# A change to a kernel

A Trainium2 kernel in raw Bass. Each change is traced through the code before it is run; then its result is given, and at the end why.

## The inputs

From the reference program:

~~~python
kernel_name = 'mk_xattn_ffn_d2_seqx_r4_8e1316'
~~~

The reference program's inputs, by name, type and shape:

~~~text
x: float32 [16, 112, 256]
ctx_1024: float32 [16, 375, 256]
mask_1x1xSxS2_ff0: float32 [1, 1, 112, 375]
mask_BxS_bk1: bool [16, 112]
L0_xattn_wq: float32 [256, 256]
L0_xattn_wk: float32 [256, 256]
L0_xattn_wv: float32 [256, 256]
L0_xattn_wo: float32 [256, 256]
L0_ffn_wr: float32 [8, 256]
L0_ffn_w1: float32 [8, 256, 1024]
L0_ffn_b1: float32 [8, 1024]
L0_ffn_w2: float32 [8, 1024, 256]
L0_ffn_b2: float32 [8, 256]
L1_ffn_gate_w: float32 [256, 8]
L1_ffn_w1: float32 [8, 256, 1024]
L1_ffn_w2: float32 [8, 1024, 256]
L1_ffn_w3: float32 [8, 256, 1024]
~~~

## The kernel

This version passes the check below. Parts that the changes do not touch are left out, as marked.

~~~python
from contextlib import ExitStack
import concourse.bass as bass
from concourse import mybir
F32 = mybir.dt.float32
F32R = mybir.dt.float32r
I32 = mybir.dt.int32
U8 = mybir.dt.uint8
ALU = mybir.AluOpType
ACT = mybir.ActivationFunctionType
AX = mybir.AxisListType
B, S, D, KEYS = 16, 112, 256, 375
H, HD = 16, 16
E, F = 8, 1024
T = B * S
N = B * H
CAP = 560
NARROW = 448
HALF = 280
ROWS = E * CAP
DUMP = ROWS
CAPX = T
ROWS2 = E * CAPX
RW, RW_ID = 268, 264
KC = 125
KP = 376
NEG_BIG = 1.0e9
EPS = 1e-5
# ... lines 28 to 38 stand in the diff
class Banks:
    def __init__(self):
        self.n, self.at, self.freed = [0, 0], {}, [None, None]
    def use(self, key, freed_by):
        bank = (self.n[0] + self.n[1]) % 2
        self.at[key] = bank, self.n[bank]
        self.n[bank] += 1
        before, self.freed[bank] = self.freed[bank], freed_by
        return bank, before
def build_kernel(nc, x, ctx_n, ctx_t, mask, bmask, wq, wk, wv, wo, wrt, w1, b1, w2, b2, gw, v1, v2, v3, const, out):
    top = ExitStack()
    with top:
        def sb(name, shape, dt=F32, at=top):
            return at.enter_context(nc.sbuf_tensor(name, shape, dt))
        def sem(name):
            return top.enter_context(nc.semaphore(name))
        def sems(name, n):
            return [sem(f"{name}{i}") for i in range(n)]
        ps = top.enter_context(nc.psum_tensor("ps", [128, 8, 512], F32))
        k_d = nc.dram_tensor("k_scratch", [2, 2, 2 * 128, KP], F32)
        q_d = nc.dram_tensor("q_scratch", [2, 2, 2 * 128, 2 * S], F32)
        xg_d = nc.dram_tensor("xg_scratch", [ROWS, D], F32)
        y_d = nc.dram_tensor("y_scratch", [ROWS + 128, D], F32)
        xg2_d = nc.dram_tensor("xg2_scratch", [ROWS2 + 128, RW], F32)
        cst = sb("cst", [128, C_N])
        XF = sb("X", [128, B, D])
        XNF = sb("XN", [128, B, RW])
        X, XN = XF[0:S], XNF[0:S]
        lg = sb("lg", [S, B, E])
        st6 = sb("st6", [S, 8, 6])
        st2 = sb("st2", [S, 8, 2])
        rs = sb("rs", [S, 8])
        epsm = sb("epsm", [S, 2])
        XT = sb("XT", [128, 3, 2, S])
        wrs = sb("wrs", [128, 2, E])
        gws = sb("gws", [128, 2, E])
        bms = sb("bms", [S, B], U8)
        posc = sb("posc", [S, B])
        zero = sb("zero", [128, 1, RW])
        R = {n: sb("r_" + n, [S, B, E]) for n in ("a", "m", "l2", "pg", "keep")}
        R2 = {n: sb("r2_" + n, [S, 2, B, E]) for n in ("sel", "w", "x")}
        mx, gate, tq = (sb(n, [S, 2, B, 1]) for n in ("mx", "gate", "tq"))
        dest = sb("dest", [S, 2, B], I32)
        msum = sb("msum", [S, 6, E])
        fl = sb("fl", [1, 2, E], I32)
        toki = sb("toki", [S, B], I32)
        ident = cst[:, C_ID:C_ID + 128]
        ov = {n: sb("o_" + n, [128, *shape], dt) for n, shape, dt in (
            ("n", [E], F32), ("i", [E, NI], F32), ("nb", [E], F32), ("end", [E], F32), ("st", [E], F32),
            ("b", [E], F32), ("c", [E], F32), ("cur", [NJ, E], F32), ("t", [NJ, E], F32), ("row", [NJ], F32),
            ("lim", [NJ], F32), ("ex", [NJ], F32), ("rowi", [NJ], I32), ("exi", [NJ], I32), ("flag", [NJ], I32))}
        WG = sb("WG", [128, NSTG, 1024])
        WH = [sb(f"WH{n}", [128, 1024], F32R) for n in range(NR0)]
        WL = [sb(f"WL{n}", [128, 1024], F32R) for n in range(NR0)]
        B1 = sb("B1", [128, E, 8])
        A = ExitStack()
        wst = WG[:, 0:3, 0:512].rearrange("p i (k n) -> p i k n", k=2)
        wqh, wql, wkh, wkl, wvh, wvl = (sb("w_" + n, [128, 2, D], F32R, at=A) for n in ("qh", "ql", "kh", "kl", "vh", "vl"))
        wos = sb("wos", [128, 2, D], at=A)
        negm = sb("negm", [S, KEYS], at=A)
        CT = sb("CT", [128, 2, 2, KP], at=A)
        CH = sb("CH", [128, 2, KP], F32R, at=A)
        CL = sb("CL", [128, 2, KP], F32R, at=A)
        XH = sb("XH", [128, 2, 2, S], F32R, at=A)
        XL = sb("XL", [128, 2, 2, S], F32R, at=A)
# ... lines 104 to 110 stand in the diff
        MN = sb("MN", [S, 4], at=A)
        PP = sb("PP", [S, 4, KEYS], at=A)
        PT = sb("PT", [KC, NPT, 3 * S], at=A)
        OR = sb("OR", [128, 2 * S], at=A)
        A.close()
        G = ExitStack()
        WH += [sb(f"WH{n}", [128, 1024], F32R, at=G) for n in range(NR0, NR)]
        WL += [sb(f"WL{n}", [128, 1024], F32R, at=G) for n in range(NR0, NR)]
        B2 = sb("B2", [S, 2, D], at=G)
        def expert_buffers(n):
            at = ExitStack()
            made = [sb(f"{name}{n}", shape, dt, at=at) for name, shape, dt in (
                ("XG", [S, 2, 5, RW], F32), ("XGH", [128, 2, CAP], F32R), ("XGL", [128, 2, CAP], F32R),
                ("HTH", [128, 8, CAP], F32R), ("HTL", [128, 8, CAP], F32R), ("GT", [128, 3, HALF], F32),
                ("YY", [S, 3, D], F32))]
            at.close()
            return made
        ebufs = [expert_buffers(0)]
        Cx = ExitStack()
        gth = sb("gth", [S, NG, D], at=Cx)
        XT3 = sb("XT3", [128, 2, 2, S], at=Cx)
        CT2 = sb("CT2", [128, 4, 2, KEYS], at=Cx)
        CN = sb("CN", [KC, 4, 3, D], at=Cx)
        NS2 = sb("NS2", [S, 2, KEYS], at=Cx)
        MN2 = sb("MN2", [S, 4], at=Cx)
        SM2 = sb("SM2", [S, 4], at=Cx)
        RC2 = sb("RC2", [S, 4], at=Cx)
        PP2 = sb("PP2", [S, 2, KEYS], at=Cx)
        PT2 = sb("PT2", [KC, 2, 3 * S], at=Cx)
        Cx.close()
        ebufs.append(expert_buffers(1))
        G.close()
        W2O, XO, YO = XF[:, 0:8, :], XNF[:, 0, :], XNF[:, 1, 0:D]
        XOT, GO = (XNF[:, n, 0:w].rearrange("p (k s) -> p k s", k=2) for n, w in ((2, 256), (3, 2 * E)))
        HO = XNF[:, 4:8, 0:256].rearrange("p a (b s) -> p a b s", b=2)
        WAF, WBF = (v.rearrange("p a b -> p (a b)")[:, 0:2048] for v in (XF[:, 8:16, :], XNF[:, 8:16, :]))
        WA, WB = (v.rearrange("p (k f) -> p k f", k=2) for v in (WAF, WBF))
        out2 = out.rearrange("b s d -> (b s) d")
        d_cst, d_x0, d_x1, d_mask, d_small, d_wo = (sem("d_" + n) for n in ("cst", "x0", "x1", "mask", "small", "wo"))
        d_wqkv, d_ct = sems("d_wqkv", 3), sems("d_ct", 2)
        d_z, d_z2 = sem("d_z"), sem("d_z2")
        d_stg = sems("d_stg", NSTG)
        mfull = sems("mfull", 2)
        setup, tok = sem("setup"), sem("tok")
        w_hi, w_lo, negm_done = sem("w_hi"), sem("w_lo"), sem("negm_done")
# ... lines 156 to 162 stand in the diff
        var2, rs2, xn2, xt2, lg2 = (sem(n) for n in ("var2", "rs2", "xn2", "xt2", "lg2"))
        rv, r_pg, r_sel, r_ms, r_dif, r_exp, r_dest, r_gate, r_fl = (sem(n) for n in (
            "rv", "r_pg", "r_sel", "r_ms", "r_dif", "r_exp", "r_dest", "r_gate", "r_fl"))
        d_sc = sems("d_sc", 8)
        d_xg, d_b2 = sems("d_xg", 2), sem("d_b2")
        xgh, xgl, h_mm, g_act, hh, hl_dve, hl_pool, y_mm, y_out = ([sem(f"{n}_{l}") for l in (0, 1)] for n in (
            "xgh", "xgl", "h_mm", "g_act", "hh", "hl_dve", "hl_pool", "y_mm", "y_out"))
        g_mul = sem("g_mul")
        d_yo, d_add = sems("d_yo", 3), sems("d_add", 3)
        d_ga, d_c2, d_cn, d_o = sems("d_ga", 4), sems("d_c2", 4), sems("d_cn", 4), sem("d_o")
        comb1, comb2, var3, rs3, xn3, xt3, sc3, min3, exp3, rc3, pt3, cp3, pv3 = (sem(n) for n in (
            "comb1", "comb2", "var3", "rs3", "xn3", "xt3", "sc3", "min3", "exp3", "rc3", "pt3", "cp3", "pv3"))
        res3, var4, rs4, xn4, xt4, lg4 = (sem(n) for n in ("res3", "var4", "rs4", "xn4", "xt4", "lg4"))
        q1_sel, q1_ms, q1_x, q1_exp, q1_dest = (sem(n) for n in ("q1_sel", "q1_ms", "q1_x", "q1_exp", "q1_dest"))
        o_n, o_flag = sem("o_n"), sem("o_flag")
        d_ow = sems("d_ow", 5)
        o_xt, o_mm, o_g, o_h, o_h2, o_y = (sem(n) for n in ("o_xt", "o_mm", "o_g", "o_h", "o_h2", "o_y"))
        class Chain:
            n, eps = 0, 0
        banks = Banks()
        def wl_of(n):
            return (wl_pool, n // 4 + 1) if n % 4 == 3 else (wl_dve, n // 4 * 3 + n % 4 + 1)
        def ring_free(n):
            m = n - NR
            if m < 4 * E:
                return (h_mm[0], 16 * (m // 4 + 1)) if m % 4 < 2 else (y_mm[0], 5 * (m // 4 + 1))
            m -= 4 * E
            return (h_mm[1], 32 * (m // 6 + 1)) if m % 6 < 4 else (y_mm[1], 5 * (m // 6 + 1))
        def row_done(layer, n):
            return (d_yo, d_add)[layer][n % 3], 16 * (n // 3 + 1)
        def stacked(slots, n):
            return slots[n % 2], STACKED * (n // 2 + 1)
        def hl_of(gi):
            return gi // 2 + 1, (gi + 1) // 2
        chunk_src = []
        for ex in range(E):
            chunk_src += [w1[ex, k * 128:(k + 1) * 128, :] for k in range(2)]
            chunk_src += [w2[ex, k * 512:(k + 1) * 512, :].rearrange("(k p) f -> p k f", p=128) for k in range(2)]
        for ex in range(E):
            for v in (v1, v3):
                chunk_src += [v[ex, k * 128:(k + 1) * 128, :] for k in range(2)]
            chunk_src += [v2[ex, k * 512:(k + 1) * 512, :].rearrange("(k p) f -> p k f", p=128) for k in range(2)]
        def chunk(c):
            return WH[c % NR], WL[c % NR]
        def batch_order():
            return [divmod(n, H) for n in range(N + 3 * H)]
        def ends_chunk(b):
            return next((i for i, (b0, nb) in enumerate(CHUNKS0) if b0 + nb - 1 == b), None)
        def ends_chunk1(b):
            return next((i for i, (b0, nb) in enumerate(CHUNKS1) if b0 + nb - 1 == b), None)
        flat = lambda v: v.rearrange("p b e -> p (b e)")
        def three(out_ap, pairs, e):
            steps = [(l[i], r[j]) for l, r in pairs for i, j in ((0, 0), (0, 1), (1, 0))]
            for n, (l, r) in enumerate(steps):
                m = e.matmul(out_ap, l, r, start=n == 0, stop=n == len(steps) - 1)
            return m
        def pe_bank(e, key, *freed_by):
            bk, before = banks.use(key, freed_by)
            if before:
                e.wait_ge(*before)
            return 6 + bk
        def full(bk):
            return mfull[bk - 6]
        def pe_x_transposes(e, src, bk):
            for k in range(2):
                t = e.transpose(ps[:, bk, k * S:(k + 1) * S], src[:, k * 128:(k + 1) * 128], ident[0:S, 0:S])
            return t
        def pe_router(e, w, j, bk):
            for k in range(2):
                t = e.matmul(ps[0:S, bk, 0:E], XT[:, j, k, :], w[:, k, :], start=k == 0, stop=k == 1)
            return t
        def pe_counts(e, c, b0, nb, bk, ms_sem):
            last = nb == 1 and c == 0
            t = e.matmul(ps[0:S, bk, 0:nb * E], cst[0:S, C_TRI:C_TRI + S], flat(R["m"][:, b0:b0 + nb, :]), start=True, stop=last)
            ones = cst[0:S, C_ONE:C_ONE + S]
            for h in range(nb - 1):
                t = e.matmul(ps[0:S, bk, (h + 1) * E:nb * E], ones,
                             R["m"][:, b0 + h:b0 + h + 1, :].broadcast_to([S, nb - 1 - h, E]), start=False, stop=h == nb - 2 and c == 0)
            if c:
                e.wait_ge(ms_sem, c)
                t = e.matmul(ps[0:S, bk, 0:nb * E], ones, msum[:, c - 1:c, :].broadcast_to([S, nb, E]), start=False, stop=True)
            return t
        def pe_attention0(e):
            def project_x(b):
                bk = pe_bank(e, ("xt", b), xl_done, b + 1)
                e.wait_ge(xn1, b + 1)
                if b == 0:
                    e.wait_ge(d_cst, 16)
                pe_x_transposes(e, XN[:, b, :], bk).then_inc(full(bk), 1)
            def project_q(p):
                bk = pe_bank(e, ("q", p), ql_done, p + 1)
                if p == 0:
                    e.wait_ge(w_lo, 2)
                e.wait_ge(xl_done, 2 * p + 2)
                xh, xl = (v.rearrange("p k b s -> p k (b s)") for v in (XH[:], XL[:]))
                for g in range(2):
                    m = three(ps[:, bk, g * 2 * S:(g + 1) * 2 * S],
                              [((wqh[:, k, g * 128:(g + 1) * 128], wql[:, k, g * 128:(g + 1) * 128]), (xh[:, k, :], xl[:, k, :]))
                               for k in range(2)], e)
                m.then_inc(full(bk), 1)
            def project_k(b, g):
                bk = pe_bank(e, ("k", b, g), kl_done, 2 * b + g + 1)
                if b == 0:
                    e.wait_ge(w_lo, 1)
                e.wait_ge(cl_done, b + 1)
                three(ps[:, bk, 0:KP], [((wkh[:, k, g * 128:(g + 1) * 128], wkl[:, k, g * 128:(g + 1) * 128]),
                                         (CH[:, k, :], CL[:, k, :])) for k in range(2)], e).then_inc(full(bk), 1)
            def project_v(b, c):
                bk = pe_bank(e, ("v", b, c), v_done, 3 * b + c + 1)
                if b == 0:
                    e.wait_ge(w_lo, 3)
                three(ps[0:KC, bk, 0:D], [((CH[:, k, c * KC:(c + 1) * KC], CL[:, k, c * KC:(c + 1) * KC]),
                                           (wvh[:, k, :], wvl[:, k, :])) for k in range(2)], e).then_inc(full(bk), 1)
            def project_out(b):
                bk = pe_bank(e, ("wo", b), xadd_done, b + 1)
                if b == 0:
                    e.wait_ge(d_wo, 16)
                e.wait_ge(orm_done, b + 1)
                for g in range(2):
                    m = e.matmul(ps[0:S, bk, 0:D], OR[:, g * S:(g + 1) * S], wos[:, g, :], start=g == 0, stop=g == 1)
                m.then_inc(full(bk), 1)
            def route_x(b):
                bk = pe_bank(e, ("x2", b), xt2, b + 1)
                e.wait_ge(xn2, b + 1)
                pe_x_transposes(e, XN[:, b, :], bk).then_inc(full(bk), 1)
            def route_logits(b):
                bk = pe_bank(e, ("rl", b), lg2, b + 1)
                if b == 0:
                    e.wait_ge(d_small, 64)
                e.wait_ge(xt2, b + 1)
                pe_router(e, wrs, b % 3, bk).then_inc(full(bk), 1)
            def route_counts(c):
                bk = pe_bank(e, ("cs", c), r_pg, c + 1)
                e.wait_ge(r_sel, c + 1)
# ... lines 297 to 310 stand in the diff
                if n >= 2:
                    e.wait_ge(cp_done, n - 1)
                for c in range(3):
                    t = e.transpose(ps[0:KC, 3 + n % 2, c * S:(c + 1) * S], PP[:, n % 4, c * KC:(c + 1) * KC], ident[0:S, 0:S])
                t.then_inc(pt_done, 1)
            def heads_values(n0, part):
                b, i0 = divmod(n0, H)
                g = i0 // 8
                if part == 0:
                    e.wait_ge(cp_done, n0 + 8)
                    e.wait_ge(v_done, 3 * b + 3)
                    if b and g == 0:
                        e.wait_ge(orm_done, b)
                o = (2 * part + g) * S
                for c in range(3):
                    for up in range(2):
                        for m in range(4):
                            n = n0 + 2 * m + up
                            v = (VV[:, b % 2, c, 4 * g + m].rearrange("p a d -> p (a d)"), cst[0:KC, C_SUM:C_SUM + 48])[part]
                            t = e.matmul(ps[32 * m:32 * m + 32, 5, o:o + S], v[:, 16 * up:16 * up + 32], PT[:, n % NPT, c * S:(c + 1) * S],
                                         start=c == 0 and up == 0, stop=c == 2 and up == 1)
                if part == 1:
                    t.then_inc(pv_done, 1)
            for g in range(2):
                project_k(0, g)
            for b in range(2):
                project_x(b)
            project_q(0)
            for c in range(3):
                project_v(0, c)
            for b, h in batch_order():
                n = b * H + h
                if 0 <= n - 3 < N:
                    head_transposes(n - 3)
                if n < N:
                    head_scores(n)
                if 0 <= n - 12 < N and n % 8 == 4:
                    heads_values(n - 12, 0)
                if 0 <= n - 14 < N and n % 8 == 6:
                    heads_values(n - 14, 1)
                if b + 1 < B:
                    if h in (1, 3):
                        project_k(b + 1, (h - 1) // 2)
                    if h in (5, 8, 10):
                        project_v(b + 1, (5, 8, 10).index(h))
                if b % 2 == 0 and b + 2 < B:
                    if h in (7, 9):
                        project_x(b + 2 + (h - 7) // 2)
                    if h == 13:
                        project_q(b // 2 + 1)
                if 1 <= b <= B:
                    if h == 9:
                        project_out(b - 1)
                    if h == 13:
                        route_x(b - 1)
                    if h == 15:
                        route_logits(b - 1)
                if b >= 2 and h == 9 and ends_chunk(b - 2) is not None:
                    route_counts(ends_chunk(b - 2))
        def pe_flags(e, layer):
            bk = pe_bank(e, ("fl", layer), r_fl, layer + 1)
            c = (len(CHUNKS0), len(CHUNKS1))[layer]
            e.wait_ge((r_ms, q1_ms)[layer], c)
            e.matmul(ps[0:1, bk, 0:E], cst[0:S, C_ONE:C_ONE + 1], msum[:, c - 1, :], start=True, stop=True).then_inc(full(bk), 1)
        def pe_experts(e, layer, between=None):
            base, per, mats = (0, 4, 1) if layer == 0 else (4 * E, 6, 2)
            XG, XGH, XGL, HTH, HTL, GT, YY = ebufs[layer]
            def transposes(ex, c0):
                u, n = ex % 2, min(2, 5 - c0)
                bk = pe_bank(e, ("g", layer, ex, c0), xgl[layer], 3 * ex + c0 // 2 + 1)
                e.wait_ge(d_xg[u], 16 * (ex // 2 + 1) + 16 * 4 * layer)
                for c in range(c0, c0 + n):
                    for k in range(2):
                        o = (c - c0) * S + k * n * S
                        t = e.transpose(ps[:, bk, o:o + S], XG[:, u, c, k * 128:(k + 1) * 128], ident[0:S, 0:S])
                t.then_inc(full(bk), 1)
            def hidden(ex, hf, width):
                cols = slice(hf * HALF, hf * HALF + width)
                for f in range(8):
                    for w in range(mats):
# ... lines 391 to 550 left out
        def act_weights_hi(e, n):
            e.wait_ge(d_stg[n % NSTG], 16 * (n // NSTG + 1))
            if n >= NR:
                e.wait_ge(*ring_free(n))
            elif n >= NR0:
                e.wait_ge(lg2, B)
            e.activation(WH[n % NR][:], WG[:, n % NSTG, :], ACT.Copy).then_inc(wh_done, 1)
        def act_attention0(e):
# ... lines 559 to 571 left out
            def q_hi(p):
                bk = ready(e, ("q", p))
                if p:
                    e.wait_ge(d_qw, 16 * p)
                e.activation(QH, ps[:, bk, 0:4 * S].rearrange("p (g s) -> p g s", g=2), ACT.Copy, scale=-0.25).then_inc(qh_done, 1)
            def k_hi(b, g):
                bk = ready(e, ("k", b, g))
                if b:
                    e.wait_ge(d_kw, 16 * b)
                e.activation(KH[:, g, :], ps[:, bk, 0:KP], ACT.Copy).then_inc(kh_done, 1)
# ... lines 582 to 620 left out
            for b, h in batch_order():
                n = b * H + h
# ... lines 623 to 645 left out
                if 8 <= b < 8 + NR0 and h == 13:
                    act_weights_hi(e, b - 8)
        def act_experts(e, layer, between=None):
# ... lines 649 to 670 left out
            if layer == 0:
                e.wait_ge(d_small, 64)
                for n in range(NR0, NR - 2):
# ... lines 674 to 740 left out
        def dve_weights_lo(e, n):
            e.wait_ge(wh_done, n + 1)
            e.tensor_tensor(WL[n % NR][:], WG[:, n % NSTG, :], WH[n % NR][:], ALU.subtract).then_inc(wl_dve, 1)
# ... lines 744 to 927 left out
        def dve_attention0(e):
# ... lines 929 to 949 left out
            def k_lo(b, g):
                bk = 6 + banks.at["k", b, g][0]
                e.wait_ge(kh_done, 2 * b + g + 1)
                e.tensor_tensor(KL[:, g, :], ps[:, bk, 0:KP], KH[:, g, :], ALU.subtract).then_inc(kl_done, 1)
# ... lines 954 to 984 left out
            for b, h in batch_order():
                n = b * H + h
# ... lines 987 to 1013 left out
                if 8 <= b < 8 + NR0 and h == 14:
# ... lines 1015 to 1018 left out
        def dve_experts(e, layer, between=None):
# ... lines 1020 to 1061 left out
            if layer == 0:
                for n in range(NR0, NR - 2):
# ... lines 1064 to 1131 left out
        def dve_overflow_table(e):
# ... lines 1133 to 1138 left out
            dve_tt(e, ov["i"][:], ov["n"][:].unsqueeze(2).broadcast_to([128, E, NI]),
                   cst[:, C_I:C_I + NI].unsqueeze(1).broadcast_to([128, E, NI]), ALU.is_gt)
            dve_red(e, ov["nb"][:].unsqueeze(2), ov["i"][:], ALU.add)
            e.wait_ge(rv, Chain.n)
            e.tensor_copy(ov["end"][:], ov["nb"][:]).then_inc(rv, 1)
            Chain.n += 1
            for ex in range(1, E):
                dve_tt(e, ov["end"][:, ex:ex + 1], ov["end"][:, ex:ex + 1], ov["end"][:, ex - 1:ex], ALU.add)
            dve_tt(e, ov["st"][:], ov["end"][:], ov["nb"][:], ALU.subtract)
            dve_tt(e, ov["cur"][:], cjb, je(ov["st"][:]), ALU.is_ge)
            dve_tt(e, ov["t"][:], cjb, je(ov["end"][:]), ALU.is_ge)
            dve_tt(e, ov["cur"][:], ov["cur"][:], ov["t"][:], ALU.subtract)
            dve_red(e, ov["ex"][:].unsqueeze(2), ov["t"][:], ALU.add)
            dve_ts(e, ov["ex"][:], ov["ex"][:], float(E - 1), 128.0, ALU.min, ALU.mult)
            dve_ts(e, ov["exi"][:], ov["ex"][:], cst[:, C_P:C_P + 1], None, ALU.add)
            dve_ts(e, ov["b"][:], ov["st"][:], -128.0, None, ALU.mult)
            dve_tt(e, ov["c"][:], ov["n"][:], ov["b"][:], ALU.subtract)
            dve_tt(e, ov["b"][:], ov["b"][:], cst[:, C_CAP2:C_CAP2 + E], ALU.add)
            for dst, v in (("row", "b"), ("lim", "c")):
                dve_tt(e, ov["t"][:], ov["cur"][:], je(ov[v][:]), ALU.mult)
                dve_red(e, ov[dst][:].unsqueeze(2), ov["t"][:], ALU.add)
            dve_ts(e, ov["t"][:, :, 0], cj, 128.0, cst[:, C_P:C_P + 1], ALU.mult, ALU.add)
            dve_ts(e, ov["t"][:, :, 0], ov["t"][:, :, 0], float(CAP), None, ALU.add)
            dve_tt(e, ov["lim"][:], ov["t"][:, :, 0], ov["lim"][:], ALU.is_lt)
            dve_tt(e, ov["row"][:], ov["row"][:], ov["t"][:, :, 0], ALU.add)
            dve_ts(e, ov["row"][:], ov["row"][:], -float(ROWS2), None, ALU.add)
            dve_tt(e, ov["row"][:], ov["row"][:], ov["lim"][:], ALU.mult)
            dve_ts(e, ov["rowi"][:], ov["row"][:], float(ROWS2), None, ALU.add)
            e.wait_ge(rv, Chain.n)
            e.tensor_scalar(ov["flag"][:], cj, ov["end"][:, E - 1:E], None, ALU.is_lt).then_inc(o_flag, 1)
        def dve_overflow(e, j):
            for o in range(8):
                n = 8 * j + o
                e.wait_ge(o_g, n + 1)
                h = HO[:, o // 2, o % 2, :]
                e.tensor_tensor(h, ps[:, o % 2 * 2 + 1, 0:128], h, ALU.mult).then_inc(o_h, 1)
            if j:
                e.wait_ge(o_y, j)
            e.wait_ge(d_ow[3], 16 * (j + 1))
            e.wait_ge(o_flag, 1)
            e.tensor_tensor(GO[:, 0, :], XO[:, D:D + E], ov["cur"][:, j, :], ALU.mult).then_inc(rv, 1)
            Chain.n += 1
            dve_red(e, GO[:, 1, 0:1], GO[:, 0, :], ALU.add)
            e.wait_ge(rv, Chain.n)
            e.wait_ge(o_h2, j + 1)
            if j:
                e.wait_ge(d_ow[4], 16 * j)
            e.tensor_scalar(YO, ps[:, 4, 0:D], GO[:, 1, 0:1], None, ALU.mult).then_inc(o_y, 1)
        def pool_weights_lo(e, n):
            e.wait_ge(wh_done, n + 1)
            e.tensor_tensor(WL[n % NR][:], WG[:, n % NSTG, :], WH[n % NR][:], ALU.subtract).then_inc(wl_pool, 1)
        def pool_rsqrt(e, i, n, var_sem, rs_sem):
            e.wait_ge(var_sem, n)
            if n > 2:
                e.wait_ge(rs_sem, n - 2)
            e.tensor_scalar(rs[:, i:i + 1], st2[:, i, 1:2], EPS, None, ALU.add).then_inc(eps, 1)
            Chain.eps += 1
            e.wait_ge(eps, Chain.eps)
            e.tensor_tensor(rs[:, i:i + 1], rs[:, i:i + 1], epsm[:, 1:2], ALU.pow).then_inc(rs_sem, 1)
        def pool_normed(e, i, b, rs_sem, xn_sem):
            e.wait_ge(rs_sem, b + 1)
            e.tensor_scalar(XN[:, b, 0:D], X[:, b, :], st2[:, i, 0:1], rs[:, i:i + 1], ALU.subtract, ALU.mult).then_inc(xn_sem, 1)
        def pool_scatter(e, layer, c):
            b0, nb = (CHUNKS0, CHUNKS1)[layer][c]
            dst, bound, wd, slots = ((xg_d, ROWS, D, d_sc), (xg2_d, ROWS2, RW, d_sc))[layer]
            e.wait_ge((r_dest, q1_dest)[layer], c + 1)
            if c == 0:
                if layer == 0:
                    e.wait_ge(d_z, 16 * (E + 2))
                else:
                    e.wait_ge(d_z2, 16 * E)
            for b in range(b0, b0 + nb):
                for d in range(2):
                    n = 2 * (B * layer + b) + d
                    if n >= 8:
                        e.wait_ge(slots[n % 8], 16 * (n // 8))
                    e.indirect_dma_start(
                        out=dst.ap()[0:bound, :], out_offset=bass.IndirectOffsetOnAxis(ap=dest[:, d, b:b + 1], axis=0),
                        in_=XN[:, b, 0:wd], in_offset=None, bounds_check=bound - 1, oob_is_err=False).then_inc(slots[n % 8], 16)
        def pool_attention0(e):
# ... lines 1219 to 1224 stand in the diff
            e.memset(XN[:, :, RW_ID:RW], 0.0).then_inc(tok, 1)
            e.iota(toki[:], [[S, B]], base=0, channel_multiplier=1).then_inc(tok, 1)
            e.wait_ge(tok, 2)
            e.tensor_copy(XN[:, :, RW_ID].bitcast(I32), toki[:]).then_inc(tok, 1)
            def context_lo(b):
                e.wait_ge(ch_done, b + 1)
                e.tensor_tensor(CL[:], CT[:, b % 2, :, :], CH[:], ALU.subtract).then_inc(cl_done, 1)
            context_lo(0)
            for b in range(2):
                pool_rsqrt(e, b, b + 1, var1, rs1)
                pool_normed(e, b, b, rs1, xn1)
            context_lo(1)
            for b, h in batch_order():
                if b + 2 < B:
                    if h == 12:
                        context_lo(b + 2)
                    if b % 2 == 0 and h in (2, 3):
                        pool_rsqrt(e, h - 2, b + h + 1, var1, rs1)
                        pool_normed(e, h - 2, b + h, rs1, xn1)
                if 1 <= b <= B and h == 11:
                    pool_rsqrt(e, 2 + (b - 1) % 2, b, var2, rs2)
                    pool_normed(e, 2 + (b - 1) % 2, b - 1, rs2, xn2)
                if b >= 3 and h == 0 and ends_chunk(b - 3) is not None:
                    pool_scatter(e, 0, ends_chunk(b - 3))
        def pool_experts(e, layer, between=None):
            base, per = (0, 4) if layer == 0 else (4 * E, 6)
            XG, XGH, XGL, HTH, HTL, GT, YY = ebufs[layer]
            def lo(n):
                if n % 4 == 3 and n < NCHUNK:
                    pool_weights_lo(e, n)
            def halves_lo(gi):
                ex, f = gi // 16, gi % 8
                cols = slice(gi // 8 % 2 * HALF, (gi // 8 % 2 + 1) * HALF)
                e.wait_ge(hh[layer], gi + 1)
                e.tensor_tensor(HTL[:, f, cols], GT[:, gi % 3, :], HTH[:, f, cols], ALU.subtract).then_inc(hl_pool[layer], 1)
            def rows_added(ex, c):
                n = 5 * ex + c
                e.wait_ge(y_out[1], n + 1)
                if c == 0:
                    if ex == 0:
                        e.wait_ge(d_o, 64)
                    for m in range(max(0, 5 * ex - 3), 5 * ex):
                        e.wait_ge(*row_done(1, m))
                    if ex == E - 1:
                        e.wait_ge(d_ow[4], 16)
                e.indirect_dma_start(
                    out=out2, out_offset=bass.IndirectOffsetOnAxis(ap=XG[:, ex % 2, c, RW_ID:RW_ID + 1].bitcast(I32), axis=0),
                    in_=YY[:, n % 3, :], in_offset=None, bounds_check=T - 1, oob_is_err=False,
                    compute_op=ALU.add).then_inc(d_add[n % 3], 16)
            if layer == 0:
                for n in range(NR0, NR - 2):
                    lo(n)
            for ex in range(E):
                for hf in range(2):
                    for f in range(8):
                        if f % 2:
                            halves_lo((ex * 2 + hf) * 8 + f)
                        if f == 5:
                            lo(base + per * ex + 8 + hf)
                for c in range(5):
                    if layer == 1:
                        rows_added(ex, c)
                    if c < per - 2:
                        lo(base + per * ex + 10 + c)
                if between and ex == E - 2:
                    between()
        def pool_attention1(e):
            def gathers(b):
                if b == 0:
                    e.wait_ge(d_z, 16 * (E + 2))
                    for n in range(5 * E - 3, 5 * E):
                        e.wait_ge(*row_done(0, n))
                for k in range(2):
                    n = 2 * b + k
                    if n >= NG:
                        e.wait_ge(comb2, (n - NG) // 2 + 1)
                    e.indirect_dma_start(out=gth[:, n % NG, :], out_offset=None, in_=y_d.ap()[:, :],
                                         in_offset=bass.IndirectOffsetOnAxis(ap=dest[:, k, b:b + 1], axis=0)).then_inc(d_ga[b % 4], 16)
            for t in range(B + 22):
                if 0 <= t < B:
                    gathers(t)
                if 0 <= t - 3 < B:
                    pool_rsqrt(e, 4 + (t - 3) % 2, t - 2, var3, rs3)
                if 0 <= t - 11 < B:
                    pool_rsqrt(e, 6 + (t - 11) % 2, t - 10, var4, rs4)
                if 0 <= t - 18 < B and ends_chunk1(t - 18) is not None:
                    pool_scatter(e, 1, ends_chunk1(t - 18))
        def pool_overflow_loads(e, j):
            if j == 0:
                e.wait_ge(o_flag, 1)
                e.wait_ge(d_o, 64)
                for i in range(8):
                    e.wait_ge(d_sc[i], 16 * 8)
                e.wait_ge(d_z, 16 * (E + 2))
            else:
                e.wait_ge(o_y, j)
                e.wait_ge(d_ow[4], 16 * j)
            rows = ov["exi"][:, j:j + 1]
            e.indirect_dma_start(out=WAF, out_offset=None, in_=v1.rearrange("e (p k) f -> (e p) (k f)", k=2),
                                 in_offset=bass.IndirectOffsetOnAxis(ap=rows, axis=0)).then_inc(d_ow[0], 16)
            e.indirect_dma_start(out=WBF, out_offset=None, in_=v3.rearrange("e (p k) f -> (e p) (k f)", k=2),
                                 in_offset=bass.IndirectOffsetOnAxis(ap=rows, axis=0)).then_inc(d_ow[1], 16)
            e.indirect_dma_start(out=W2O.rearrange("p k f -> p (k f)"), out_offset=None,
                                 in_=v2.rearrange("e (p k) f -> (e p) (k f)", k=8),
                                 in_offset=bass.IndirectOffsetOnAxis(ap=rows, axis=0)).then_inc(d_ow[2], 16)
            e.indirect_dma_start(out=XO, out_offset=None, in_=xg2_d.ap()[:, :],
                                 in_offset=bass.IndirectOffsetOnAxis(ap=ov["rowi"][:, j:j + 1], axis=0)).then_inc(d_ow[3], 16)
        def pool_overflow_add(e, j, before):
            e.wait_ge(o_y, j + 1)
            for m in before:
                e.wait_ge(*row_done(1, m))
            e.indirect_dma_start(
                out=out2, out_offset=bass.IndirectOffsetOnAxis(ap=XO[:, RW_ID:RW_ID + 1].bitcast(I32), axis=0),
                in_=YO, in_offset=None, bounds_check=T - 1, oob_is_err=False, compute_op=ALU.add).then_inc(d_ow[4], 16)
        def pool_overflow(e, j):
            pool_overflow_loads(e, j)
            pool_overflow_add(e, j, range(5 * E - 3, 5 * E))
            e.wait_ge(d_ow[4], 16 * (j + 1))
        def sp_chunk(e, n):
            if n >= NCHUNK:
                return
            if n < NSTG:
                e.wait_ge(w_lo, 3)
            else:
                e.wait_ge(*wl_of(n - NSTG))
            dst = WG[:, n % NSTG, :]
            if len(chunk_src[n].shape) == 3:
                dst = dst.rearrange("p (k f) -> p k f", k=4)
            e.dma_start(dst, chunk_src[n]).then_inc(d_stg[n % NSTG], 16)
        def sp_attention0(e):
            def context(b):
                if b >= 2:
                    e.wait_ge(cl_done, b - 1)
                e.dma_start(CT[:, b % 2, :, 0:KEYS], ctx_t[b].rearrange("(k p) n -> p k n", p=128)).then_inc(d_ct[b % 2], 16)
            def stack(dst, scratch, terms, landed):
                for up in range(2):
# ... lines 1361 to 1367 stand in the diff
                    e.wait_ge(*stacked(d_kst, b - 2))
                e.dma_start(k_d.ap()[b % 2].rearrange("t (g p) n -> p (t g) n", p=128),
# ... lines 1370 to 1375 stand in the diff
            def write_q(p):
                e.wait_ge(ql_done, p + 1)
                if p >= 2:
                    e.wait_ge(*stacked(d_qst, p - 2))
                e.dma_start(q_d.ap()[p % 2].rearrange("t (g p) n -> p (t g) n", p=128),
                            QHL[:].bitcast(F32).rearrange("p t g n -> p (t g) n")).then_inc(d_qw, 16)
            def stack_q(p):
                e.wait_ge(d_qw, 16 * (p + 1))
                if p >= 2:
                    e.wait_ge(qk_done, 2 * H * (p - 1))
                stack(QST[:, p % 2], q_d.ap()[p % 2], QTERMS, d_qst[p % 2])
            def cleared(dst, wd, pitch, ex):
                v = dst.ap()[ex * pitch:(ex + 1) * pitch, :].rearrange("(p c) d -> p c d", p=S)
                return e.dma_start(v, zero[0:S, :, 0:wd].broadcast_to([S, pitch // S, wd]))
            context(0)
            e.dma_start(wst[:, 0, :, :], wk.rearrange("(k p) n -> p k n", p=128)).then_inc(d_wqkv[0], 16)
            e.dma_start(X[:, 0:2, :], x[0:2].rearrange("b s d -> s b d")).then_inc(d_x0, 16)
            e.dma_start(cst[:], const).then_inc(d_cst, 16)
            for i, src in enumerate((wq, wv)):
                e.dma_start(wst[:, i + 1, :, :], src.rearrange("(k p) n -> p k n", p=128)).then_inc(d_wqkv[i + 1], 16)
            e.dma_start(negm[:], mask).then_inc(d_mask, 16)
            context(1)
            write_k(0)
            write_q(0)
            stack_k(0)
            stack_q(0)
            e.dma_start(X[:, 2:B, :], x[2:B].rearrange("b s d -> s b d")).then_inc(d_x1, 16)
            e.dma_start(wos[:], wo.rearrange("(g p) n -> p g n", p=128)).then_inc(d_wo, 16)
            e.dma_start(B1[:], b1).then_inc(d_small, 16)
            e.dma_start(wrs[:], wrt.rearrange("(k p) n -> p k n", p=128)).then_inc(d_small, 16)
            e.dma_start(gws[:], gw.rearrange("(k p) n -> p k n", p=128)).then_inc(d_small, 16)
            e.dma_start(bms[:], bmask).then_inc(d_small, 16)
            context(2)
            for n in range(NSTG):
                sp_chunk(e, n)
            e.wait_ge(setup, 5)
            e.dma_start(y_d.ap()[ROWS:ROWS + 128, :], zero[:, 0, 0:D]).then_inc(d_z, 16)
            e.dma_start(xg2_d.ap()[ROWS2:ROWS2 + 128, :], zero[:, 0, :]).then_inc(d_z, 16)
            for b in range(B):
                if b + 1 < B:
                    write_k(b + 1)
                if b + 3 < B:
                    context(b + 3)
                if b + 1 < B:
                    stack_k(b + 1)
                if b % 2 == 0 and b + 2 < B:
                    write_q(b // 2 + 1)
                if b < E // 2:
                    for ex in (2 * b, 2 * b + 1):
                        cleared(xg_d, D, CAP, ex).then_inc(d_z, 16)
                elif b - E // 2 < E:
                    cleared(xg2_d, RW, CAPX, b - E // 2).then_inc(d_z2, 16)
                if b % 2 == 0 and b + 2 < B:
                    stack_q(b // 2 + 1)
            for n in range(NSTG, NSTG + NR0):
                sp_chunk(e, n)
        def sp_experts(e, layer):
            base, per = (0, 4) if layer == 0 else (4 * E, 6)
            XG, XGH, XGL, HTH, HTL, GT, YY = ebufs[layer]
            src, pitch, wd = ((xg_d, CAP, D), (xg2_d, CAPX, RW))[layer]
            def gathered(ex):
                u = ex % 2
                if ex == 0:
                    for i in range(8):
                        e.wait_ge(d_sc[i], 16 * 4 * (layer + 1))
                if ex >= 2:
                    if layer == 0:
                        e.wait_ge(xgh[0], 3 * (ex - 1))
                    else:
                        for m in range(5 * (ex - 1) - 3, 5 * (ex - 1)):
                            e.wait_ge(*row_done(1, m))
                e.dma_start(XG[:, u, :, 0:wd], src.ap()[ex * pitch:ex * pitch + CAP, :].rearrange("(c p) d -> p c d", p=S)).then_inc(d_xg[u], 16)
                if layer == 0:
                    if ex >= 2:
                        e.wait_ge(y_out[0], 5 * (ex - 1))
                    e.dma_start(B2[:, u, :], b2[ex:ex + 1, :].broadcast_to([S, D])).then_inc(d_b2, 16)
            def rows(ex, c):
                n = 5 * ex + c
                e.wait_ge(y_out[0], n + 1)
# ... lines 1455 to 1457 left out
            if layer == 0:
                for n in range(NSTG + NR0, NR + 2):
                    sp_chunk(e, n)
            for ex in range(E):
# ... lines 1462 to 1465 left out
                for c in range(5):
                    if layer == 0:
                        rows(ex, c)
# ... lines 1469 to 1552 left out
def kernel(x, ctx_1024, mask_1x1xSxS2_ff0, mask_BxS_bk1, L0_xattn_wq, L0_xattn_wk, L0_xattn_wv, L0_xattn_wo,
# ... lines 1554 to 1569 left out
    aps = [nc.dram_tensor("in_" + n, a.shape, mybir.dt.from_np(a.dtype), kind="ExternalInput").ap()
# ... lines 1571 to 1575 left out
~~~

## The check

Each version is built for the chip and then run in the instruction-level simulator with its race detector on. The run must end, and the outputs must be finite and agree with the reference within bounds. A version can fail by a data race, a semaphore race, a deadlock, NaN or inf, wrong values, a read of memory that it has not written, or a refusal by the build. The simulator fills memory that was never written with NaN and refuses most reads of bytes that still belong to an earlier tile.

## Change 1, to the kernel above

~~~diff
--- before.py
+++ after.py
@@ -28,11 +28,12 @@
 C_ID, C_TRI, C_ONE, C_RANK, C_CAP, C_CAP2, C_I, C_J, C_P, C_SUM, C_N = \
     0, 128, 240, 368, 376, 384, 392, 402, 422, 424, 472
 NI, NJ = 10, 20
-NR, NR0, NSTG = 10, 3, 4
+NR, NR0, NSTG = 10, 1, 4
 NCHUNK = 80
 NG = 8
 KTERMS, QTERMS = (0, 0, 1), (0, 1, 0)
 STACKED = 16 * 2 * 3
+ROWS_KQ = 112
 NPT = 12
 CHUNKS0 = ((0, 4), (4, 4), (8, 4), (12, 3), (15, 1))
 CHUNKS1 = ((0, 3), (3, 3), (6, 3), (9, 3), (12, 2), (14, 2))
@@ -104,7 +105,7 @@
         QHL = sb("QHL", [128, 2, 2, 2 * S], F32R, at=A)
         KHL = sb("KHL", [128, 2, 2, KP], F32R, at=A)
         QH, QL, KH, KL = QHL[:, 0], QHL[:, 1], KHL[:, 0], KHL[:, 1]
-        QST = sb("QST", [128, 2, H // 2, 2 * S], F32R, at=A)
+        QST = sb("QST", [128, 2, 2, H // 2, 2 * S], F32R, at=A)
         KST = sb("KST", [128, 2, H // 2, KP], F32R, at=A)
         VV = sb("VV", [KC, 2, 3, H // 2, 3, HD], at=A)
         NS = sb("NS", [S, 4, KEYS], at=A)
@@ -156,7 +157,7 @@
         wh_done, wl_dve, wl_pool = sem("wh_done"), sem("wl_dve"), sem("wl_pool")
         ch_done, cl_done, xh_done, xl_done, qh_done, ql_done, kh_done, kl_done, v_done = (sem(n) for n in (
             "ch_done", "cl_done", "xh_done", "xl_done", "qh_done", "ql_done", "kh_done", "kl_done", "v_done"))
-        d_qst, d_kst, d_qw, d_kw = sems("d_qst", 2), sems("d_kst", 2), sem("d_qw"), sem("d_kw")
+        d_qst, d_kst, d_qw, d_kw, stack_z = sems("d_qst", 2), sems("d_kst", 2), sem("d_qw"), sem("d_kw"), sem("stack_z")
         qk_done, min_done, exp_done, pt_done, cp_done, pv_done, inv_done, orm_done, xadd_done = (sem(n) for n in (
             "qk_done", "min_done", "exp_done", "pt_done", "cp_done", "pv_done", "inv_done", "orm_done", "xadd_done"))
         var1, rs1, xn1, eps = (sem(n) for n in ("var1", "rs1", "xn1", "eps"))
@@ -297,14 +298,14 @@
                 pe_counts(e, c, *CHUNKS0[c], bk, r_ms).then_inc(full(bk), 1)
             def head_scores(n):
                 b, i = divmod(n, H)
-                j, up = i // 2, 64 * (i % 2)
+                j, up = i // 2, i % 2
                 if i == 0:
                     e.wait_ge(*stacked(d_kst, b))
                     e.wait_ge(*stacked(d_qst, b // 2))
                 if n >= 3:
                     e.wait_ge(min_done, n - 2)
                 o = b % 2 * S
-                e.matmul(ps[0:S, n % 3, 0:KP], QST[up:up + 48, b // 2 % 2, j, o:o + S], KST[up:up + 48, b % 2, j, :],
+                e.matmul(ps[0:S, n % 3, 0:KP], QST[0:ROWS_KQ, b // 2 % 2, up, j, o:o + S], KST[0:ROWS_KQ, b % 2, j, :],
                          start=True, stop=True).then_inc(qk_done, 1)
             def head_transposes(n):
                 e.wait_ge(exp_done, n + 1)
@@ -1219,6 +1220,8 @@
             e.memset(epsm[:, 1:2], -0.5).then_inc(setup, 1)
             e.memset(CT[:, :, :, KEYS:KP], 0.0).then_inc(setup, 1)
             e.memset(VV[:, :, :, :, 1, :], 0.0).then_inc(setup, 1)
+            e.memset(QST[:].bitcast(F32), 0.0).then_inc(stack_z, 1)
+            e.memset(KST[:].bitcast(F32), 0.0).then_inc(stack_z, 1)
             e.memset(zero[:], 0.0).then_inc(setup, 1)
             e.wait_ge(setup, 4)
             e.memset(zero[:, :, RW_ID:RW_ID + 1], 1.0).then_inc(setup, 1)
@@ -1361,7 +1364,7 @@
                     for t in range(3):
                         p = 64 * up + 16 * t
                         rows = scratch[terms[t]].rearrange("(j e d) n -> e d j n", e=2, d=HD)[up]
-                        e.dma_start(dst[p:p + 16].bitcast(F32), rows).then_inc(landed, 16)
+                        e.dma_start((dst[p:p + 16, up] if len(dst.shape) == 4 else dst[p:p + 16]).bitcast(F32), rows).then_inc(landed, 16)
             def write_k(b):
                 e.wait_ge(kl_done, 2 * b + 2)
                 if b >= 2:
@@ -1370,6 +1373,8 @@
                             KHL[:].bitcast(F32).rearrange("p t g n -> p (t g) n")).then_inc(d_kw, 16)
             def stack_k(b):
                 e.wait_ge(d_kw, 16 * (b + 1))
+                if b == 0:
+                    e.wait_ge(stack_z, 2)
                 if b >= 2:
                     e.wait_ge(qk_done, H * (b - 1))
                 stack(KST[:, b % 2], k_d.ap()[b % 2], KTERMS, d_kst[b % 2])
~~~

### Trace

1. The diff, in order.
 - Constants: `NR0` 3 to 1, new `ROWS_KQ = 112`. This touches the WH/WL split between `top` and `G`, the early weight chunks, and the loop ranges on ACT, DVE, Pool and SP.
 - `QST` gains a dimension: [128, 2, 2, 8, 224], indexed slot, up, j, column.
 - New semaphore `stack_z`.
 - `head_scores`: `up` is now 0 or 1. The operands are `QST[0:112, slot, up, j, o:o+S]` and `KST[0:112, slot, j, :]`, and the output bank `n % 3` is unchanged.
 - Pool: two memsets of QST and KST, each incrementing `stack_z`.
 - `stack`: a 4-dimensional `dst` is written at `dst[p:p+16, up]`.
 - `stack_k(0)`: SP waits for `stack_z` 2.

2. Space. QST was 2·8·224·4 = 14336 B per partition and is now 28672 B, so phase A grows by 14336 B. Two WH and two WL of 4096 B each leave `top`, which frees 16384 B. The peak of phase A falls by 2048 B. In phase G the same four buffers return as WH1, WH2, WL1 and WL2, so `top` plus the G lists has the same sum, and B2, `ebufs` and the Cx tensors keep their addresses. Space closes.

3. Semaphore supply. The printed declarations add up to about 155 with `stack_z`, against the 256 on the core, of which some are reserved, so one more likely fits.

4. Do the score operands give the old product? Slab `up` of QST receives terms at p = 64·up + 16·t, with t = 0, 1, 2. For up = 0 these are rows 0-47, and for up = 1 rows 64-111. KST has head 2j in rows 0-47 and head 2j+1 in rows 64-111. For n = 0 (i = 0, j = 0, up = 0), Q rows 0-47 are data and rows 48-111 zero; K rows 48-63 are zero and rows 64-111 hold head 1's finite K. The sum is over rows 0-47 only. For n = 1, slab 1 has data in rows 64-111 and zeros in 0-63, so the sum is head 1's. For n = 255: b = 15, i = 15, j = 7, up = 1, Q slot 7 % 2 = 1, o = 112, K slot 1. The product is the same. The terms QTERMS (0,1,0) and KTERMS (0,0,1) still meet row by row.

5. Do the zero rows stay zero? The only printed writers of QST are the memset and `stack`. `stack` for up writes slab up at 64·up to 64·up+47, so the other half of each slab and rows 48-63 are never overwritten. KST rows 48-63 likewise. Both slots are covered, because the memsets take `QST[:]` and `KST[:]` whole.

6. Shapes in `stack`. `stack_q` passes `QST[:, p % 2]`, which is [128, 2, 8, 224] and has length 4. `dst[p:p+16, up]` is therefore [16, 8, 224], against `rows` [16 d, 8 j, 224]. `stack_k` passes [128, 8, 376], of length 3, and takes the old branch: [16, 8, 376]. Partition steps are in dim 0 only. Both match.

7. Matmul legality. Both operands start at partition 0 and span 112. The stationary operand has 112 columns, the moving one 376, and the output is 376 fp32 in one bank. The operands are F32R as before. One K = 112 matmul replaces a matmul at rows 0 or 64, so no row tiles now write side by side.

8. Memset legality. Pool writes SBUF, through an fp32 bitcast of the same width. QST has four free dimensions, but they are contiguous (7168 elements) and describe one run. KST has 2·8·376 = 6016 elements. The passing code bitcasts the same tensors to F32 for its DMAs, so the bitcast itself is accepted.

9. Can a stacking DMA overtake a memset? SP's order is `write_k(0)`, `write_q(0)`, `stack_k(0)`, `stack_q(0)`. `stack_k(0)` waits `stack_z` 2 before its first DMA, and only the two memsets increment it. `stack_q(0)` has no `stack_z` wait of its own, but SP issues it later, after the value 2 has been seen. `stack_k(1)` into slot 1 and `stack_q(1)` also come later on SP. Since 2 is the full total, no partial set of increments can meet the wait.

10. Can PE read rows whose writer is not ordered? At i = 0 it waits `stacked(d_kst, b)`, 96·(b//2+1), which is all six DMAs of 16, and `stacked(d_qst, b//2)`. The wider read of K rows 64-111 by an even head is covered by the same 96. The zeros are ordered memset, `stack_z`, SP, DMA completion, PE. For reuse, `stack_k(2)` waits `qk_done` 16, meaning every head of batch 0. `stack_q(2)` waits 32, every head of batches 0 and 1. `stack_k(15)` waits 224, through batch 13. Closed on both sides.

11. Does a Pool memset wait on SP? The printed memsets stand among the setup memsets, which carry no wait until `e.wait_ge(setup, 4)`. That count uses `setup`, not `stack_z`, so its meaning is unchanged. The lines just above them are not printed. No cycle appears.

12. Chunk schedule with NR0 = 1. In attention, `8 <= b < 9` leaves hi(0) at h = 13 and, at h = 14, the matching DVE step whose body is not printed. SP loads chunks 0-3, and after its loop only chunk 4, waiting `wl_of(0)` = (`wl_dve`, 1). In experts, SP runs range(5, 12). Chunk 5 waits `wl_dve` 2, chunk 6 `wl_dve` 3, chunk 7 `wl_pool` 1, chunk 8 `wl_dve` 4, and chunk 11 `wl_pool` 2. ACT, DVE and Pool loop over range(1, 8): Pool takes 3 and 7, and the DVE filter line is unseen. The waits need exactly chunks 1-7 converted, which those loops supply. Sequence numbers stay contiguous and no chunk is skipped or doubled.

13. Could the later conversion deadlock? hi(1) needs `d_stg[1]` 16, loaded early, and `lg2` 16, which does not depend on chunk 5. SP finishes its attention work after lo(0), and waits for lo(1) before it loads chunk 5. The attention DMAs that routing needs are already issued by then. The chain unwinds.

14. Do WH1 and WH2, now laid over A, get written too early? For n = 1 and 2, `elif n >= NR0: e.wait_ge(lg2, B)` applies. `lg2` 16 follows the last route logits, which follow project_out(15), the last score, value and stacking reads. WL1 and WL2 follow `wh_done` 2 and 3, hence the same wait. A's own addresses move down by 16384 B, but every G buffer's first write is behind `lg2` or the scatters (`d_sc` 64), so which A tensor lies beneath does not matter on the printed lines. WH0 and WL0, written at b = 8, remain in `top`.

15. Weighing. The riskiest new access is PE's read of the zero rows 48-63 and of the opposite half slab. It is closed by `e.wait_ge(stack_z, 2)` ahead of the stacking DMAs that PE waits for. The second risk, early writes to WH1, is closed by the `lg2` wait following NR0. Unseen loop bodies on DVE leave a little doubt. The forecast is a pass.

Verdict before the run: it passes the check (chance of passing: 90 in 100).

### Result

The version passed the check. It also gave the right result on a Trainium2 chip.

## Why change 1 passed

A near version was refused by the build:

~~~text
AssertionError: ran out of SBUF while allocating tensor PT (dt.float32[125, 12, 336]); need 16128B, have 7472B (base=221872, top=229344)
  line 1578, in kernel: build_kernel(nc, *aps, out)
  line 114, in build_kernel: PT = sb("PT", [KC, NPT, 3 * S], at=A)
  line 53, in sb: return at.enter_context(nc.sbuf_tensor(name, shape, dt))
~~~

From that version to this one:

~~~diff
--- before.py
+++ after.py
@@ -29,5 +29,5 @@
     0, 128, 240, 368, 376, 384, 392, 402, 422, 424, 472
 NI, NJ = 10, 20
-NR, NR0, NSTG = 10, 3, 4
+NR, NR0, NSTG = 10, 1, 4
 NCHUNK = 80
 NG = 8
~~~

The limit that this edit strains is SBUF while the phase A tensors are allocated. `QST = sb("QST", [128, 2, 2, H // 2, 2 * S], F32R, at=A)` takes 28672 B per partition, against 14336 B before.

With `NR0` at 3 the build refused PT: it needs 16128 B and had 7472 B (base 221872, top 229344), 8656 B short. The line that makes room is `NR, NR0, NSTG = 10, 1, 4`. It moves WH1, WH2, WL1 and WL2, 4 · 4096 = 16384 B, out of `top`. The base in the message's terms is then 205488 and PT's end about 221,600, and OR's 896 B bring the end to about 222,500, below 229344. The near version and this one differ only in that line, so the message pins this part.

The four buffers return under `G`, after `A.close()`, over phase A's space. Their early write is held back by `elif n >= NR0: e.wait_ge(lg2, B)` in `act_weights_hi`, which follows the last route logits; the WL writes follow it through `wh_done`. Chunks 1 and 2 now take that branch as well, since the test uses the same constant. The capacity rule comes from the message; the ordering comes from the code.

The trace in hindsight. The forecast was right. Step 2 decided it: 14336 B added and 16384 B freed is a net fall of 2048 B, and the near version's message agrees with those sizes.

Step 14 has one false clause, "A's own addresses move down by 16384 B". That holds only up to and including QST. From KST onward, through PT, the shift is 2048 B, because QST grew by 14336 B. Its `lg2` argument does not depend on the figure. Step 11 is also wrong that lines just above the setup memsets are not printed: the hunk starts at line 1219, the first line of the body of `pool_attention0`, so all four increments counted by `e.wait_ge(setup, 4)` are shown, and its conclusion stands.

Steps 12 and 14 rested partly on left-out lines: the DVE step at h = 14, the DVE filter over `range(NR0, NR - 2)`, and the first writes of some G buffers. The pass in the simulator and the right result on the chip settle the doubt about deadlock for this version.

To carry over. When an edit enlarges a tensor in a tight SBUF phase and pays for it by moving ring buffers to a later, overlapping scope, add up the bytes of the tight phase. Then check that each moved buffer's first write waits for the end of the phase beneath it.
